# A change to a kernel

A Trainium2 kernel in Tile for eight cores. Each change is traced through the code before it is run; then its result is given, and at the end why.

## The inputs

From the reference program:

~~~python
kernel_name = 'mk_adj_ffn_d1_adj_r2_e09bed'
~~~

The reference program's inputs, by name, type and shape, before any split over the cores:

~~~text
x: bfloat16 [128, 128, 256]
adj: bfloat16 [128, 128]
L0_gnn_Wq: bfloat16 [256, 256]
L0_gnn_bq: bfloat16 [256]
L0_gnn_Wk: bfloat16 [256, 256]
L0_gnn_bk: bfloat16 [256]
L0_gnn_Wv: bfloat16 [256, 256]
L0_gnn_bv: bfloat16 [256]
L0_gnn_Wo: bfloat16 [256, 256]
L0_gnn_bo: bfloat16 [256]
L0_ffn_Wg: bfloat16 [256, 8]
L0_ffn_bg: bfloat16 [8]
L0_ffn_W1: bfloat16 [8, 256, 384]
L0_ffn_b1: bfloat16 [8, 384]
L0_ffn_W2: bfloat16 [8, 384, 256]
L0_ffn_b2: bfloat16 [8, 256]
~~~

## The kernel

This version passes the check below.

~~~python
import numpy as np
import concourse.bass as bass
from concourse import mybir
BF = mybir.dt.bfloat16
HF = mybir.dt.float16
F32 = mybir.dt.float32
I32 = mybir.dt.int32
U32 = mybir.dt.uint32
ALU = mybir.AluOpType
AF = mybir.ActivationFunctionType
AX = mybir.AxisListType
NB, D, NE, HID = 16, 256, 8, 384
SCALE = float(1.0 / np.sqrt(32.0))
DEN_SCALE = 2.0 ** -14
NSEG = 2
TPS = NB // NSEG
CAP = TPS * 128
BS = 256
NBLK = (2 * CAP - NE) // BS + NE
CAPS = CAP + BS
ROWS = NE * CAPS + BS
def input_shard_spec():
    return {"x": (("core_a", "core_b", "hbm"), None, None)}
def kernel(tc, ins, outs):
    import contextlib
    nc = tc.nc
    out = outs[0]
    g = lambda n: ins["L0_" + n]
    with contextlib.ExitStack() as st:
        st.enter_context(nc.allow_low_precision(reason="integer-valued indices and counts"))
        cst = st.enter_context(tc.sbuf_pool(name="cst", bufs=1))
        wk = st.enter_context(tc.sbuf_pool(name="wk", bufs=2))
        fk = st.enter_context(tc.sbuf_pool(name="fk", bufs=3))
        ast = st.enter_context(contextlib.ExitStack())
        pa = ast.enter_context(tc.psum_pool(name="pa", bufs=1))
        psc = pa.tile([128, 4, 2, 2, 128], F32, name="psc")
        pq = [pa.tile([128, 512], F32, name=f"pq{i}") for i in range(2)]
        pxp = pa.tile([128, 2, D], F32, name="pxp")
        ptt = pa.tile([128, 2, 512], HF, name="ptt")
        ptp = ptt[:, 0, :]
        pta = ptt[:, 1, :].rearrange("p (a n) -> p a n", a=2)
        prr = pq[1][:, 256:512]
        x_sb = cst.tile([128, NB, D], BF, name="x_sb")
        wq = cst.tile([128, 2, D], BF, name="wq")
        wkk = cst.tile([128, 2, D], BF, name="wkk")
        wv = cst.tile([128, 2, D], BF, name="wv")
        wo = cst.tile([128, 2, D], BF, name="wo")
        wg = cst.tile([128, 2, NE], BF, name="wg")
        w1 = cst.tile([128, NE * 2 * HID], BF, name="w1")
        w2 = cst.tile([128, NE * 3 * D], BF, name="w2")
        adj = cst.tile([128, 128], BF, name="adj")
        brow = cst.tile([8, 128], BF, name="brow")
        b1r = cst.tile([NE, HID], BF, name="b1r")
        bo_row = cst.tile([1, D], BF, name="bo_row")
        bg_row = cst.tile([128, NE], BF, name="bg_row")
        xr = ins["x"].rearrange("b t d -> t b d")
        nc.sync.dma_start(out=x_sb[:, 0:2, :], in_=xr[:, 0:2, :])
        nc.scalar.dma_start(out=wq[:], in_=g("gnn_Wq").rearrange("(c p) n -> p c n", p=128))
        nc.sync.dma_start(out=x_sb[:, 2:4, :], in_=xr[:, 2:4, :])
        nc.scalar.dma_start(out=wkk[:], in_=g("gnn_Wk").rearrange("(c p) n -> p c n", p=128))
        nc.sync.dma_start(out=brow[0:2, :], in_=g("gnn_bq").rearrange("(c p) -> c p", p=128))
        nc.sync.dma_start(out=brow[2:4, :], in_=g("gnn_bk").rearrange("(c p) -> c p", p=128))
        nc.sync.dma_start(out=brow[4:6, :], in_=g("gnn_bv").rearrange("(c p) -> c p", p=128))
        nc.scalar.dma_start(out=adj[:], in_=ins["adj"][:, :])
        nc.scalar.dma_start(out=wv[:], in_=g("gnn_Wv").rearrange("(c p) n -> p c n", p=128))
        nc.scalar.dma_start(out=wo[:], in_=g("gnn_Wo").rearrange("(c p) n -> p c n", p=128))
        nc.sync.dma_start(out=bo_row[:], in_=g("gnn_bo").rearrange("(o n) -> o n", o=1))
        nc.sync.dma_start(out=wg[:], in_=g("ffn_Wg").rearrange("(c p) n -> p c n", p=128))
        nc.gpsimd.dma_start(out=bg_row[:], in_=g("ffn_bg").rearrange("(o n) -> o n", o=1).to_broadcast([128, NE]))
        nc.sync.dma_start(out=x_sb[:, 4:8, :], in_=xr[:, 4:8, :])
        nc.sync.dma_start(out=b1r[:], in_=g("ffn_b1")[:, :])
        for k in range(2, 4):
            nc.sync.dma_start(out=x_sb[:, 4 * k:4 * k + 4, :], in_=xr[:, 4 * k:4 * k + 4, :])
        b2all = cst.tile([128, NE * D], BF, name="b2all")
        zt = cst.tile([128, 2 * D], HF, name="zt")
        nc.vector.memset(zt[:].bitcast(F32), 0.0)
        zin = zt[:].rearrange("p (a d) -> p a d", a=2)
        xg = [nc.dram_tensor(f"xg{s}", (ROWS, D), HF) for s in range(NSEG)]
        yg = [nc.dram_tensor(f"yg{s}", (NBLK * BS, D), HF) for s in range(NSEG)]
        def late_loads(dep):
            nc.gpsimd.tensor_copy(w1[:, 0:1], dep)
            nc.gpsimd.tensor_copy(w2[:, 0:1], dep)
            nc.gpsimd.tensor_copy(b2all[:, 0:1], dep)
            for s in range(NSEG):
                nc.sync.dma_start(out=xg[s][NE * CAPS:ROWS, :].rearrange("(p a) d -> p a d", a=2), in_=zin)
            nc.sync.dma_start(out=w1[:].rearrange("p (e c n) -> p e c n", e=NE, c=2), in_=g("ffn_W1").rearrange("e (c p) n -> p e c n", p=128))
            nc.sync.dma_start(out=w2[:].rearrange("p (e c n) -> p e c n", e=NE, c=3), in_=g("ffn_W2").rearrange("e (c p) n -> p e c n", p=128))
            nc.sync.dma_start(out=b2all[:], in_=g("ffn_b2").rearrange("(o e) n -> o (e n)", o=1).to_broadcast([128, NE * D]))
        idh = cst.tile([128, 128], HF, name="idh")
        idb = cst.tile([128, 128], BF, name="idb")
        nc.gpsimd.memset(idb[:], 1.0)
        nc.gpsimd.affine_select(out=idb[:], in_=idb[:], pattern=[[-1, 128]], compare_op=ALU.is_equal,
                                fill=0.0, base=0, channel_multiplier=1)
        nc.vector.tensor_copy(idh[:], idb[:])
        mhalf = cst.tile([128, 4], F32, name="mhalf")
        nc.gpsimd.memset(mhalf[:], -0.5)
        row1 = cst.tile([128, 128], HF, name="row1")
        nc.gpsimd.memset(row1[:], 0.0)
        nc.gpsimd.memset(row1[0:1, :], 1.0)
        bo_f = cst.tile([128, D], HF, name="bo_f")
        nc.gpsimd.memset(bo_f[:], 0.0)
        mb = cst.tile([128, 128], BF, name="mb")
        big = 1e9 / SCALE
        nc.vector.tensor_scalar(out=mb[:], in0=adj[:], scalar1=big, scalar2=-big, op0=ALU.mult, op1=ALU.add)
        ones_h = cst.tile([128, 128], HF, name="ones_h")
        nc.gpsimd.memset(ones_h[:], 1.0)
        tri = cst.tile([128, 128], HF, name="tri")
        nc.gpsimd.affine_select(out=tri[:], in_=ones_h[:], pattern=[[1, 128]], compare_op=ALU.is_gt,
                                fill=0.0, base=0, channel_multiplier=-1)
        iota_e = cst.tile([128, NE], F32, name="iota_e")
        iota_i = cst.tile([128, 64], I32, name="iota_i")
        nc.gpsimd.iota(iota_i[:, 0:NE], pattern=[[1, NE]], base=0, channel_multiplier=0)
        nc.vector.tensor_copy(iota_e[:], iota_i[:, 0:NE])
        iota_b = cst.tile([128, NBLK], F32, name="iota_b")
        nc.gpsimd.iota(iota_i[:, 8:8 + NBLK], pattern=[[1, NBLK]], base=0, channel_multiplier=0)
        nc.vector.tensor_copy(iota_b[:], iota_i[:, 8:8 + NBLK])
        iota_p = cst.tile([128, 1], F32, name="iota_p")
        nc.gpsimd.iota(iota_i[:, 40:41], pattern=[[1, 1]], base=0, channel_multiplier=1)
        nc.vector.tensor_copy(iota_p[:], iota_i[:, 40:41])
        ebase = cst.tile([128, NE], F32, name="ebase")
        nc.vector.tensor_scalar(out=ebase[:], in0=iota_e[:], scalar1=float(CAPS), scalar2=None, op0=ALU.mult)
        b256 = cst.tile([128, NBLK], F32, name="b256")
        nc.vector.tensor_scalar(out=b256[:], in0=iota_b[:], scalar1=float(BS), scalar2=None, op0=ALU.mult)
        i256 = cst.tile([128, CAP // BS], F32, name="i256")
        nc.vector.tensor_scalar(out=i256[:], in0=iota_b[:, 0:CAP // BS], scalar1=float(BS), scalar2=None, op0=ALU.mult)
        le8 = cst.tile([128, NE, NE], F32, name="le8")
        nc.vector.tensor_tensor(out=le8[:], in0=iota_e[:].unsqueeze(1).to_broadcast([128, NE, NE]),
                                in1=iota_e[:].unsqueeze(2).to_broadcast([128, NE, NE]), op=ALU.is_le)
        bT = cst.tile([128, 8], F32, name="bT")
        tb = ptp.bitcast(BF)
        nc.tensor.transpose(tb[:, 0:6], brow[0:6, :], idb[0:6, 0:6])
        nc.vector.tensor_copy(bT[:, 0:6], tb[:, 0:6])
        bvT = cst.tile([128, 2], BF, name="bvT")
        nc.vector.tensor_copy(bvT[:], tb[:, 4:6])
        pb = pq[0]
        for c in range(2):
            nc.tensor.matmul(pb[0:1, 0:D], bvT[:, c:c + 1], wo[:, c, :], start=(c == 0), stop=(c == 1))
        nc.vector.tensor_tensor(out=bo_f[0:1, :], in0=pb[0:1, 0:D], in1=bo_row[:], op=ALU.add)
        x1 = cst.tile([128, NB, D], F32, name="x1")
        oh = cst.tile([128, NB, 2, NE], HF, name="oh")
        posi = cst.tile([128, NB, 2], I32, name="posi")
        gidx = cst.tile([128, NB, 2], I32, name="gidx")
        gt = cst.tile([128, NB, 2], F32, name="gt")
        mxs = cst.tile([128, NB, 8], F32, name="mxs")
        xn = cst.tile([128, NB, D], HF, name="xn")
        v = cst.tile([128, 8, 8, 33], HF, name="v")
        nc.gpsimd.memset(v[:, :, :, 32:33], DEN_SCALE)
        def rstd(mv, n, nm):
            rs = wk.tile([128, n], F32, name="rs" + nm)
            ve = wk.tile([128, n], F32, name="ve" + nm)
            nc.vector.tensor_scalar(out=ve[:], in0=mv[:, :, 1], scalar1=1e-5, scalar2=None, op0=ALU.add)
            nc.gpsimd.tensor_tensor(out=rs[:], in0=ve[:], in1=mhalf[:, 0:n], op=ALU.pow)
            return rs
        mv1, rs1 = {}, {}
        def ln1_stats(n):
            q, j = n // 4, n % 4
            if j == 0:
                mv1[q] = wk.tile([128, 4, 2], F32, name="mva", bufs=3)
            stt = wk.tile([128, 6], F32, name="stta")
            nc.vector.bn_stats(out=stt[:], in_=x_sb[:, n, :])
            nc.vector.bn_aggr(out=mv1[q][:, j, :], in_=stt[:])
            if j == 3:
                rs1[q] = rstd(mv1[q], 4, "a")
        def ln1_apply(q):
            for j in range(4):
                nc.vector.tensor_scalar(out=xn[:, 4 * q + j, :], in0=x_sb[:, 4 * q + j, :], scalar1=mv1[q][:, j, 0:1],
                                        scalar2=rs1[q][:, j:j + 1], op0=ALU.subtract, op1=ALU.mult)
        qkv = {}
        def qkv_group(q, bk):
            xnT = wk.tile([128, 2, 512], HF, name="xnT")
            qT = wk.tile([128, 2, 512], HF, name="qT")
            kT = wk.tile([128, 2, 512], HF, name="kT")
            qkv[q] = (qT, kT)
            def tr(c):
                for j in range(4):
                    nc.tensor.transpose(ptp[:, 128 * j:128 * j + 128], xn[:, 4 * q + j, 128 * c:128 * c + 128], idh[:])
                nc.vector.tensor_copy(xnT[:, c, :], ptp)
            def proj_qk(w, dst, b0, c):
                po = bk[b0 + c]
                for k in range(2):
                    nc.tensor.matmul(po, w[:, k, 128 * c:128 * c + 128], xnT[:, k, :], start=(k == 0), stop=(k == 1))
                nc.scalar.activation(dst[:, c, :], po, AF.Identity, bias=bT[:, b0 + c:b0 + c + 1])
            def proj_v(jj):
                po = bk[4 + jj]
                for j in range(2):
                    for k in range(2):
                        nc.tensor.matmul(po[:, D * j:D * j + D], xnT[:, k, 128 * (2 * jj + j):128 * (2 * jj + j) + 128], wv[:, k, :],
                                         start=(k == 0), stop=(k == 1))
                vs = 4 * (q % 2) + 2 * jj
                nc.scalar.copy(v[:, vs:vs + 2, :, 0:32], po.rearrange("p (j h d) -> p j h d", j=2, h=8))
            return [lambda: tr(0), lambda: tr(1), lambda: proj_qk(wq, qT, 0, 0), lambda: proj_qk(wq, qT, 0, 1),
                    lambda: proj_qk(wkk, kT, 2, 0), lambda: proj_qk(wkk, kT, 2, 1), lambda: proj_v(0), lambda: proj_v(1)]
        Es = {}
        def scores(n):
            qT, kT = qkv[n // 4]
            t0, hb = 128 * (n % 4), n % 2
            for r in range(4):
                nc.tensor.matmul(psc[:, r, hb], mb[:], idb[:].unsqueeze(1).to_broadcast([128, 2, 128]),
                                 start=True, stop=False, skip_group_check=True)
            for c in range(2):
                for r in range(4):
                    nc.tensor.matmul(psc[:, r, hb, c, :], kT[32 * r:32 * r + 32, c, t0:t0 + 128],
                                     qT[32 * r:32 * r + 32, c, t0:t0 + 128], start=False,
                                     stop=(c == 1), skip_group_check=True)
            E_ = wk.tile([128, 4, 2, 128], BF, name="E_", bufs=3)
            nc.scalar.activation(E_[:], psc[:, :, hb], AF.Exp, scale=SCALE)
            Es[n] = E_
        ans = {}
        def attnv(n):
            E_ = Es.pop(n)
            hb = n % 2
            nm = psc[:, :, hb].rearrange("p r c n -> p r (c n)")[:, :, 0:66].rearrange("p r (c d) -> p r c d", c=2)
            for c in range(2):
                for r in range(4):
                    nc.tensor.matmul(nm[:, r, c, :], E_[:, r, c, :], v[:, n % 8, 4 * c + r, :], start=True, stop=True, skip_group_check=True)
            rec = wk.tile([128, 4, 2], F32, name="rec")
            nc.vector.reciprocal(rec[:], nm[:, :, :, 32])
            an = wk.tile([128, 2, 4, 32], HF, name="an", bufs=3)
            nc.vector.tensor_scalar(out=rec[:], in0=rec[:], scalar1=DEN_SCALE, scalar2=None, op0=ALU.mult)
            nc.vector.tensor_tensor(out=an[:].rearrange("p c r d -> p r c d"), in0=nm[:, :, :, 0:32],
                                    in1=rec[:].unsqueeze(3).to_broadcast([128, 4, 2, 32]), op=ALU.mult)
            ans[n] = an
        mv2s, xn2s, rss, aTs = {}, {}, {}, {}
        def proj_t(n):
            an = ans.pop(n)
            tp = pta[:, n % 2, :].rearrange("p (c n) -> p c n", c=2)
            for c in range(2):
                nc.tensor.transpose(tp[:, c, :], an[:, c].rearrange("p h d -> p (h d)"), idh[:])
            aT = wk.tile([128, 2, 128], HF, name="aT")
            nc.vector.tensor_copy(aT[:], tp)
            aTs[n] = aT
            xp = pxp[:, n % 2, :]
            nc.tensor.matmul(xp, idb[:], x_sb[:, n, :], start=True, stop=False, skip_group_check=True)
            nc.tensor.matmul(xp, row1[:], bo_f[:], start=False, stop=False, skip_group_check=True)
        def proj_o(n):
            aT = aTs.pop(n)
            xp = pxp[:, n % 2, :]
            for c in range(2):
                nc.tensor.matmul(xp, aT[:, c, :], wo[:, c, :], start=False, stop=(c == 1), skip_group_check=True)
            nc.scalar.copy(x1[:, n, :], xp)
        def ln2_stats(n):
            xp = pxp[:, n % 2, :]
            if n % 2 == 0:
                mv2s[n // 2] = wk.tile([128, 2, 2], F32, name="mvb")
            mv = mv2s[n // 2]
            stt = wk.tile([128, 6], F32, name="sttb")
            nc.vector.bn_stats(out=stt[:], in_=xp)
            nc.vector.bn_aggr(out=mv[:, n % 2, :], in_=stt[:])
            if n % 2 == 1:
                rss[n // 2] = rstd(mv, 2, "b")
        def ln2_apply(u):
            mv, rs = mv2s.pop(u), rss.pop(u)
            xn2 = wk.tile([128, 2, D], HF, name="xn2", bufs=5)
            for j in range(2):
                nc.vector.tensor_scalar(out=xn2[:, j, :], in0=x1[:, 2 * u + j, :], scalar1=mv[:, j, 0:1],
                                        scalar2=rs[:, j:j + 1], op0=ALU.subtract, op1=ALU.mult)
            xn2s[u] = xn2
        def route_t(u):
            xn2 = xn2s[u]
            tp = ptp.rearrange("p (c j n) -> p c j n", c=2, j=2)
            for c in range(2):
                for j in range(2):
                    nc.tensor.transpose(tp[:, c, j, :], xn2[:, j, 128 * c:128 * c + 128], idh[:])
            xn2T = wk.tile([128, 2, 256], HF, name="xn2T")
            nc.vector.tensor_copy(xn2T[:], tp.rearrange("p c j n -> p c (j n)"))
            xn2s[u, "T"] = xn2T
        def route_r(u):
            xn2T = xn2s.pop((u, "T"))
            rp = prr[:, 0:16].rearrange("p (j e) -> p j e", j=2)
            for j in range(2):
                for c in range(2):
                    nc.tensor.matmul(rp[:, j, :], xn2T[:, c, 128 * j:128 * j + 128], wg[:, c, :],
                                     start=(c == 0), stop=(c == 1), skip_group_check=True)
        acc_prev = [None]
        As = {}
        def route_top(u):
            t = 2 * u
            rp = prr[:, 0:16].rearrange("p (j e) -> p j e", j=2)
            s = wk.tile([128, 2, NE], F32, name="s")
            nc.vector.tensor_tensor(out=s[:], in0=rp, in1=bg_row[:].unsqueeze(1).to_broadcast([128, 2, NE]), op=ALU.add)
            ix = wk.tile([128, 2, 8], U32, name="ix")
            for j in range(2):
                nc.vector.max(out=mxs[:, t + j, :], in_=s[:, j, :])
            for j in range(2):
                nc.vector.max_index(out=ix[:, j, :], in_max=mxs[:, t + j, :], in_values=s[:, j, :])
            ixf = wk.tile([128, 2, 2], F32, name="ixf")
            nc.vector.tensor_copy(ixf[:], ix[:, :, 0:2])
            nc.vector.tensor_tensor(out=oh[:, t:t + 2], in0=iota_e[:].unsqueeze(1).unsqueeze(1).to_broadcast([128, 2, 2, NE]),
                                    in1=ixf[:].unsqueeze(3).to_broadcast([128, 2, 2, NE]), op=ALU.is_equal)
            A = wk.tile([128, 2, NE], HF, name="A")
            nc.vector.tensor_tensor(out=A[:], in0=oh[:, t:t + 2, 0, :], in1=oh[:, t:t + 2, 1, :], op=ALU.add)
            As[u] = A
        def route_rank(u):
            t = 2 * u
            A = As.pop(u)
            rk = prr[:, 16:32].rearrange("p (j e) -> p j e", j=2)
            first = t % TPS == 0
            for j in range(2):
                nc.tensor.matmul(rk[:, j, :], tri[:], A[:, j, :], start=True, stop=(first and j == 0), skip_group_check=True)
                if not first:
                    nc.tensor.matmul(rk[:, j, :], ones_h[:], acc_prev[0][:], start=False, stop=(j == 0), skip_group_check=True)
                if j == 1:
                    nc.tensor.matmul(rk[:, j, :], ones_h[:], A[:, 0, :], start=False, stop=True, skip_group_check=True)
            acc = wk.tile([128, NE], HF, name="acc", bufs=3)
            nc.gpsimd.tensor_tensor(out=acc[:], in0=A[:, 0, :], in1=A[:, 1, :], op=ALU.add)
            if not first:
                nc.gpsimd.tensor_tensor(out=acc[:], in0=acc[:], in1=acc_prev[0][:], op=ALU.add)
            acc_prev[0] = acc
        def route_pos(u):
            t = 2 * u
            rk = prr[:, 16:32].rearrange("p (j e) -> p j e", j=2)
            rkb = wk.tile([128, 2, NE], F32, name="rkb")
            nc.vector.tensor_tensor(out=rkb[:], in0=rk, in1=ebase[:].unsqueeze(1).to_broadcast([128, 2, NE]), op=ALU.add)
            tmp = wk.tile([128, 2, 2, NE], F32, name="tmp")
            nc.vector.tensor_tensor(out=tmp[:], in0=oh[:, t:t + 2], in1=rkb[:].unsqueeze(2).to_broadcast([128, 2, 2, NE]), op=ALU.mult)
            nc.vector.tensor_reduce(out=posi[:, t:t + 2, :], in_=tmp[:], axis=AX.X, op=ALU.add)
        def scatter(u, j):
            t = 2 * u
            seg = t // TPS
            for k in range(2):
                inst = nc.gpsimd.indirect_dma_start(
                    out=xg[seg][:, :], out_offset=bass.IndirectOffsetOnAxis(ap=posi[:, t + j, k:k + 1], axis=0),
                    in_=xn2s[u][:, j, :], in_offset=None)
                tc.declare_no_dep(inst.ins, group=f"sc{seg}", reason="scatters write distinct rows")
                tc.add_to_no_dep_group(f"sc{seg}", inst.ins)
        def gates(seg):
            a, b = seg * TPS, (seg + 1) * TPS
            d12 = wk.tile([128, TPS], F32, name="d12")
            nc.vector.tensor_tensor(out=d12[:], in0=mxs[:, a:b, 1], in1=mxs[:, a:b, 0], op=ALU.subtract)
            ge = wk.tile([128, TPS], F32, name="ge")
            nc.scalar.activation(ge[:], d12[:], AF.Exp)
            gp = wk.tile([128, TPS], F32, name="gp")
            nc.vector.tensor_scalar(out=gp[:], in0=ge[:], scalar1=1.0, scalar2=None, op0=ALU.add)
            nc.vector.reciprocal(gt[:, a:b, 0], gp[:])
            nc.vector.tensor_tensor(out=gt[:, a:b, 1], in0=gt[:, a:b, 0], in1=ge[:], op=ALU.mult)
        def table(seg, tabs):
            gates(seg)
            cp = prr[:, 32:40]
            nc.tensor.matmul(cp, ones_h[:], acc_prev[0][:], start=True, stop=True, skip_group_check=True)
            yield 1
            pofs = wk.tile([1, NE], I32, name="pofs")
            nc.vector.tensor_tensor(out=pofs[:], in0=cp[0:1], in1=ebase[0:1], op=ALU.add)
            _, pads = nc.values_load_multi_w_load_instructions(pofs[0:1, :], engines=[mybir.EngineType.SP], min_val=0, max_val=NE * CAPS)
            for e in range(NE):
                inst = nc.sync.dma_start(out=xg[seg][bass.ds(pads[e], BS), :].rearrange("(p a) d -> p a d", a=2), in_=zin)
                tc.declare_no_dep(inst.ins, group=f"sc{seg}", reason="pad rows lie past the scattered rows")
                tc.add_to_no_dep_group(f"sc{seg}", inst.ins)
            n256 = CAP // BS
            gtm = wk.tile([128, NE, n256], F32, name="gtm")
            nc.vector.tensor_tensor(out=gtm[:], in0=cp.unsqueeze(2).to_broadcast([128, NE, n256]),
                                    in1=i256[:].unsqueeze(1).to_broadcast([128, NE, n256]), op=ALU.is_gt)
            nbk = wk.tile([128, NE], F32, name="nbk")
            nc.vector.tensor_reduce(out=nbk[:], in_=gtm[:], axis=AX.X, op=ALU.add)
            lm = wk.tile([128, NE, NE], F32, name="lm")
            nc.vector.tensor_tensor(out=lm[:], in0=le8[:], in1=nbk[:].unsqueeze(1).to_broadcast([128, NE, NE]), op=ALU.mult)
            ends = wk.tile([128, NE], F32, name="ends")
            nc.vector.tensor_reduce(out=ends[:], in_=lm[:], axis=AX.X, op=ALU.add)
            geb = wk.tile([128, NBLK, NE], F32, name="geb")
            nc.vector.tensor_tensor(out=geb[:], in0=iota_b[:].unsqueeze(2).to_broadcast([128, NBLK, NE]),
                                    in1=ends[:].unsqueeze(1).to_broadcast([128, NBLK, NE]), op=ALU.is_ge)
            ebk = wk.tile([128, NBLK], F32, name="ebk")
            nc.vector.tensor_reduce(out=ebk[:], in_=geb[:], axis=AX.X, op=ALU.add)
            voff = wk.tile([128, NE], F32, name="voff")
            nc.vector.tensor_scalar(out=voff[:], in0=nbk[:], scalar1=-float(BS), scalar2=float(CAPS), op0=ALU.mult, op1=ALU.add)
            nc.vector.tensor_tensor(out=geb[:], in0=geb[:], in1=voff[:].unsqueeze(1).to_broadcast([128, NBLK, NE]), op=ALU.mult)
            off = wk.tile([128, NBLK], F32, name="off")
            nc.vector.tensor_reduce(out=off[:], in_=geb[:], axis=AX.X, op=ALU.add)
            nc.vector.tensor_tensor(out=off[:], in0=off[:], in1=b256[:], op=ALU.add)
            tbl = wk.tile([1, 3, NBLK], I32, name="tbl")
            nc.vector.tensor_scalar(out=tbl[:, 0, :], in0=off[0:1, :], scalar1=float(NE * CAPS), scalar2=None, op0=ALU.min)
            nc.vector.tensor_scalar(out=tbl[:, 1, :], in0=ebk[0:1, :], scalar1=float(NE - 1), scalar2=768.0, op0=ALU.min, op1=ALU.mult)
            nc.vector.tensor_scalar(out=tbl[:, 2, :], in0=ebk[0:1, :], scalar1=float(NE - 1), scalar2=float(D), op0=ALU.min, op1=ALU.mult)
            ohb = wk.tile([NE, NBLK], BF, name="ohb")
            nc.vector.tensor_scalar(out=ohb[:], in0=ebk[0:NE, :], scalar1=iota_p[0:NE, :], scalar2=None, op0=ALU.is_equal)
            yield 1
            bps = prr[:, 48:48 + 3 * NBLK].rearrange("p (c b) -> p c b", c=3)
            for c in range(3):
                nc.tensor.matmul(bps[:, c, :], b1r[:, 128 * c:128 * c + 128], ohb[:], start=True, stop=True, skip_group_check=True)
            yield 1
            bias = wk.tile([128, 3, NBLK], F32, name="bias")
            nc.vector.tensor_copy(bias[:], bps)
            dl = wk.tile([128, NE], F32, name="dl")
            nc.vector.tensor_tensor(out=dl[:], in0=ends[:], in1=nbk[:], op=ALU.subtract)
            nc.vector.scalar_tensor_tensor(out=dl[:], in0=dl[:], scalar=float(BS), in1=ebase[:], op0=ALU.mult, op1=ALU.subtract)
            a, b = seg * TPS, (seg + 1) * TPS
            dm = wk.tile([128, TPS, 2, NE], F32, name="dm")
            nc.vector.tensor_tensor(out=dm[:], in0=oh[:, a:b], in1=dl[:].unsqueeze(1).unsqueeze(1).to_broadcast([128, TPS, 2, NE]), op=ALU.mult)
            dr = wk.tile([128, TPS, 2], F32, name="dr")
            nc.vector.tensor_reduce(out=dr[:], in_=dm[:], axis=AX.X, op=ALU.add)
            nc.vector.tensor_tensor(out=gidx[:, a:b, :], in0=dr[:], in1=posi[:, a:b, :], op=ALU.add)
            _, offs = nc.values_load_multi_w_load_instructions(tbl[0:1, 0, :], engines=[mybir.EngineType.SP], min_val=0, max_val=NE * CAPS)
            tabs.append((offs, tbl, bias))
        def table_regs(offs, tbl, bias):
            _, wofs = nc.values_load_multi_w_load_instructions(tbl[0:1, 1, :], engines=[mybir.EngineType.PE], min_val=0, max_val=(NE - 1) * 768)
            _, eids = nc.values_load_multi_w_load_instructions(tbl[0:1, 2, :], engines=[mybir.EngineType.DVE], min_val=0, max_val=(NE - 1) * D)
            return offs, wofs, eids, bias
        def block(seg, b, offs, wofs, eids, bias):
            xb = fk.tile([128, 2, D], HF, name="xb", bufs=5)
            nc.sync.dma_start(out=xb[:], in_=xg[seg][bass.ds(offs[b], BS), :].rearrange("(j p) d -> p j d", p=128))
            tp = pf.tile([128, 2, 2, 128], HF, name="tpb")
            for c in range(2):
                for j in range(2):
                    nc.tensor.transpose(tp[:, c, j, :], xb[:, j, 128 * c:128 * c + 128], idh[:])
            xT = fk.tile([128, 2, 256], HF, name="xT")
            nc.vector.tensor_copy(xT[:], tp[:].rearrange("p c j n -> p c (j n)"))
            hT = fk.tile([128, 3, 256], HF, name="hT")
            ps = pf.tile([128, 4, 256], F32, name="ps1")
            for c in range(3):
                for k in range(2):
                    nc.tensor.matmul(ps[:, c, :], w1[:, bass.ds(wofs[b] + (k * HID + 128 * c), 128)], xT[:, k, :],
                                     start=(k == 0), stop=(k == 1))
                nc.scalar.activation(hT[:, c, :], ps[:, c, :], AF.Gelu, bias=bias[:, c, b:b + 1])
            yp = pf.tile([128, 2, D], F32, name="yp")
            for j in range(2):
                for c in range(3):
                    nc.tensor.matmul(yp[:, j, :], hT[:, c, 128 * j:128 * j + 128], w2[:, bass.ds(wofs[b] + c * D, D)],
                                     start=(c == 0), stop=(c == 2))
            yb = fk.tile([128, 2, D], HF, name="yb")
            nc.vector.tensor_tensor(out=yb[:], in0=yp[:], in1=b2all[:, bass.ds(eids[b], D)].unsqueeze(1).to_broadcast([128, 2, D]), op=ALU.add)
            nc.sync.dma_start(out=yg[seg][BS * b:BS * b + BS, :].rearrange("(j p) d -> p j d", p=128), in_=yb[:])
        def combine(q):
            seg = 4 * q // TPS
            ob = fk.tile([128, 4, D], BF, name="ob", bufs=4)
            for j in range(4):
                t = 4 * q + j
                ys = []
                for k in range(2):
                    y = fk.tile([128, D], HF, name=f"y{k}")
                    nc.gpsimd.indirect_dma_start(out=y[:], out_offset=None, in_=yg[seg][:, :],
                                                 in_offset=bass.IndirectOffsetOnAxis(ap=gidx[:, t, k:k + 1], axis=0))
                    ys.append(y)
                nc.vector.scalar_tensor_tensor(out=x1[:, t, :], in0=ys[0][:], scalar=gt[:, t, 0:1], in1=x1[:, t, :],
                                               op0=ALU.mult, op1=ALU.add)
                nc.vector.scalar_tensor_tensor(out=ob[:, j, :], in0=ys[1][:], scalar=gt[:, t, 1:2], in1=x1[:, t, :],
                                               op0=ALU.mult, op1=ALU.add)
            dst = cst.tile([128, 8, 4, D], BF, name=f"ev{q}")
            with tc.collective(replica_groups=[list(range(8))], shared_outs=[dst[:]], sems=1) as cc:
                (recv,) = cc.sems
                cc.remote_dma_broadcast_einops(dst[:], ob[:], remote_sem=recv, repeat="R p j f -> S p R j f")
                cc.wait_inc(recv, 16, acquire=[dst[:]])
            for r in range(8):
                eng = nc.sync if r % 2 == 0 else nc.scalar
                eng.dma_start(out=out[16 * r + 4 * q:16 * r + 4 * q + 4].rearrange("b t d -> t b d"), in_=dst[:, r])
        for i in range(14):
            nc.tensor.matmul(pq[1][:], zt[:, 0:128], zt[:], start=True, stop=True)
        for n in range(4):
            ln1_stats(n)
        ln1_apply(0)
        ms = st.enter_context(contextlib.ExitStack())
        ms.enter_context(tc.manual_schedule(engines={mybir.EngineType.PE, mybir.EngineType.Activation, mybir.EngineType.DVE, mybir.EngineType.Pool}))
        banks0 = [psc[:, r].rearrange("p b c n -> p (b c n)") for r in range(4)] + [pq[0][:], pxp[:].rearrange("p a n -> p (a n)")]
        for i, f in enumerate(qkv_group(0, banks0)):
            f()
            if i == 2:
                late_loads(qkv[0][0][:, 0, 0:1])
            if 2 <= i < 6:
                ln1_stats(i + 2)
        scores(0)
        ln1_apply(1)
        tabs = []
        pend = []
        gens = []
        NU = NB // 2
        for n in range(NB + 7):
            m = n - 1
            odd = n % 2 == 1
            if n % 4 == 0 and n // 4 + 1 < 4:
                if n // 4 + 1 >= 2:
                    ln1_apply(n // 4 + 1)
                pend = qkv_group(n // 4 + 1, [pq[0][:]] * 6)
            if 0 <= m < NB:
                proj_t(m)
            for ge in list(gens):
                if next(ge, 0) == 0:
                    gens.remove(ge)
            if odd:
                u = (n - 7) // 2
                if 0 <= u < NU:
                    route_pos(u)
                    scatter(u, 0)
                    scatter(u, 1)
                    if (2 * u + 2) % TPS == 0:
                        gens.append(table(u // (TPS // 2), tabs))
                u = (n - 3) // 2
                if 0 <= u < NU:
                    ln2_apply(u)
            else:
                u = (n - 4) // 2
                if 0 <= u < NU:
                    route_t(u)
                u = (n - 6) // 2
                if 0 <= u < NU:
                    route_rank(u)
            if n < NB:
                attnv(n)
            if pend:
                pend.pop(0)()
            if 0 <= m < NB:
                proj_o(m)
                ln2_stats(m)
            if n + 1 < NB:
                scores(n + 1)
            if n + 8 < NB:
                ln1_stats(n + 8)
            if pend:
                pend.pop(0)()
            if odd:
                u = (n - 5) // 2
                if 0 <= u < NU:
                    route_top(u)
            else:
                u = (n - 4) // 2
                if 0 <= u < NU:
                    route_r(u)
        while gens:
            for ge in list(gens):
                if next(ge, 0) == 0:
                    gens.remove(ge)
        ms.close()
        ast.close()
        pf = st.enter_context(tc.psum_pool(name="pf", bufs=2, reuse_waits="tile"))
        tabs[0] = table_regs(*tabs[0])
        for b in range(NBLK):
            if b == 6:
                tabs[1] = table_regs(*tabs[1])
            block(0, b, *tabs[0])
        for q in range(2):
            combine(q)
        for b in range(NBLK):
            block(1, b, *tabs[1])
        for q in range(2, 4):
            combine(q)
~~~

## The check

Each version is built for the chip and then run in the instruction-level simulator with its race detector on. The run must end, and the outputs must be finite and agree with the reference within bounds. A version can fail by a data race, a semaphore race, a deadlock, NaN or inf, wrong values, a read of memory that it has not written, or a refusal by the build. The simulator fills memory that was never written with NaN and refuses most reads of bytes that still belong to an earlier tile. Tile gives a tile its slot at its first write; tiles of one tag take their slots in the order in which the code first writes them, while other ready work may be reordered; a deadlock over slots is found when the kernel is built.

## Change 1, to the kernel above

~~~diff
--- before.py
+++ after.py
@@ -33,13 +33,12 @@
         fk = st.enter_context(tc.sbuf_pool(name="fk", bufs=3))
         ast = st.enter_context(contextlib.ExitStack())
         pa = ast.enter_context(tc.psum_pool(name="pa", bufs=1))
-        psc = pa.tile([128, 4, 2, 2, 128], F32, name="psc")
-        pq = [pa.tile([128, 512], F32, name=f"pq{i}") for i in range(2)]
+        psc = [pa.tile([128, 2, 2, 128], F32, name=f"psc{r}") for r in range(4)]
+        pq = pa.tile([128, 512], F32, name="pq")
+        pn = pa.tile([128, 512], F32, name="pn")
         pxp = pa.tile([128, 2, D], F32, name="pxp")
-        ptt = pa.tile([128, 2, 512], HF, name="ptt")
-        ptp = ptt[:, 0, :]
-        pta = ptt[:, 1, :].rearrange("p (a n) -> p a n", a=2)
-        prr = pq[1][:, 256:512]
+        ptp = pa.tile([128, 512], HF, name="ptp")
+        prr = pn[:, 320:512]
         x_sb = cst.tile([128, NB, D], BF, name="x_sb")
         wq = cst.tile([128, 2, D], BF, name="wq")
         wkk = cst.tile([128, 2, D], BF, name="wkk")
@@ -127,12 +126,12 @@
         nc.vector.tensor_tensor(out=le8[:], in0=iota_e[:].unsqueeze(1).to_broadcast([128, NE, NE]),
                                 in1=iota_e[:].unsqueeze(2).to_broadcast([128, NE, NE]), op=ALU.is_le)
         bT = cst.tile([128, 8], F32, name="bT")
-        tb = ptp.bitcast(BF)
+        tb = ptp[:].bitcast(BF)
         nc.tensor.transpose(tb[:, 0:6], brow[0:6, :], idb[0:6, 0:6])
         nc.vector.tensor_copy(bT[:, 0:6], tb[:, 0:6])
         bvT = cst.tile([128, 2], BF, name="bvT")
         nc.vector.tensor_copy(bvT[:], tb[:, 4:6])
-        pb = pq[0]
+        pb = pq
         for c in range(2):
             nc.tensor.matmul(pb[0:1, 0:D], bvT[:, c:c + 1], wo[:, c, :], start=(c == 0), stop=(c == 1))
         nc.vector.tensor_tensor(out=bo_f[0:1, :], in0=pb[0:1, 0:D], in1=bo_row[:], op=ALU.add)
@@ -152,29 +151,41 @@
             nc.gpsimd.tensor_tensor(out=rs[:], in0=ve[:], in1=mhalf[:, 0:n], op=ALU.pow)
             return rs
         mv1, rs1 = {}, {}
+        def run(*gs):
+            gs = list(gs)
+            while gs:
+                for x in list(gs):
+                    if next(x, 0) == 0:
+                        gs.remove(x)
+        def seq(*gs):
+            for x in gs:
+                yield from x
         def ln1_stats(n):
             q, j = n // 4, n % 4
             if j == 0:
                 mv1[q] = wk.tile([128, 4, 2], F32, name="mva", bufs=3)
-            stt = wk.tile([128, 6], F32, name="stta")
+            stt = wk.tile([128, 6], F32, name="stta", bufs=4)
             nc.vector.bn_stats(out=stt[:], in_=x_sb[:, n, :])
+            yield 1
             nc.vector.bn_aggr(out=mv1[q][:, j, :], in_=stt[:])
-            if j == 3:
-                rs1[q] = rstd(mv1[q], 4, "a")
+        def ln1_fin(q):
+            rs1[q] = rstd(mv1[q], 4, "a")
         def ln1_apply(q):
             for j in range(4):
                 nc.vector.tensor_scalar(out=xn[:, 4 * q + j, :], in0=x_sb[:, 4 * q + j, :], scalar1=mv1[q][:, j, 0:1],
                                         scalar2=rs1[q][:, j:j + 1], op0=ALU.subtract, op1=ALU.mult)
+                yield 1
         qkv = {}
-        def qkv_group(q, bk):
+        def qkv_group(q, bk=None):
             xnT = wk.tile([128, 2, 512], HF, name="xnT")
             qT = wk.tile([128, 2, 512], HF, name="qT")
             kT = wk.tile([128, 2, 512], HF, name="kT")
             qkv[q] = (qT, kT)
+            bk = bk or [pq[:]] * 6
             def tr(c):
                 for j in range(4):
                     nc.tensor.transpose(ptp[:, 128 * j:128 * j + 128], xn[:, 4 * q + j, 128 * c:128 * c + 128], idh[:])
-                nc.vector.tensor_copy(xnT[:, c, :], ptp)
+                nc.vector.tensor_copy(xnT[:, c, :], ptp[:])
             def proj_qk(w, dst, b0, c):
                 po = bk[b0 + c]
                 for k in range(2):
@@ -191,63 +202,69 @@
             return [lambda: tr(0), lambda: tr(1), lambda: proj_qk(wq, qT, 0, 0), lambda: proj_qk(wq, qT, 0, 1),
                     lambda: proj_qk(wkk, kT, 2, 0), lambda: proj_qk(wkk, kT, 2, 1), lambda: proj_v(0), lambda: proj_v(1)]
         Es = {}
-        def scores(n):
-            qT, kT = qkv[n // 4]
-            t0, hb = 128 * (n % 4), n % 2
+        def scores(u):
+            qT, kT = qkv[u // 2]
+            o = 256 * (u % 2)
             for r in range(4):
-                nc.tensor.matmul(psc[:, r, hb], mb[:], idb[:].unsqueeze(1).to_broadcast([128, 2, 128]),
+                nc.tensor.matmul(psc[r][:], mb[:], idb[:].unsqueeze(1).to_broadcast([128, 4, 128]),
                                  start=True, stop=False, skip_group_check=True)
+            E_ = wk.tile([128, 4, 2, 2, 128], BF, name="E_")
+            for b in range(2):
+                t0 = o + 128 * b
+                for c in range(2):
+                    for r in range(4):
+                        nc.tensor.matmul(psc[r][:, b, c, :], kT[32 * r:32 * r + 32, c, t0:t0 + 128],
+                                         qT[32 * r:32 * r + 32, c, t0:t0 + 128], start=False,
+                                         stop=(b == 1 and c == 1), skip_group_check=True)
+            for r in range(4):
+                nc.scalar.activation(E_[:, r], psc[r][:], AF.Exp, scale=SCALE)
+            Es[u] = E_
+        ans = {}
+        nm = pn[:, 0:264].rearrange("p (h d) -> p h d", h=8)
+        def attnv_mm(u, b):
+            E_ = Es[u]
             for c in range(2):
                 for r in range(4):
-                    nc.tensor.matmul(psc[:, r, hb, c, :], kT[32 * r:32 * r + 32, c, t0:t0 + 128],
-                                     qT[32 * r:32 * r + 32, c, t0:t0 + 128], start=False,
-                                     stop=(c == 1), skip_group_check=True)
-            E_ = wk.tile([128, 4, 2, 128], BF, name="E_", bufs=3)
-            nc.scalar.activation(E_[:], psc[:, :, hb], AF.Exp, scale=SCALE)
-            Es[n] = E_
-        ans = {}
-        def attnv(n):
-            E_ = Es.pop(n)
-            hb = n % 2
-            nm = psc[:, :, hb].rearrange("p r c n -> p r (c n)")[:, :, 0:66].rearrange("p r (c d) -> p r c d", c=2)
-            for c in range(2):
-                for r in range(4):
-                    nc.tensor.matmul(nm[:, r, c, :], E_[:, r, c, :], v[:, n % 8, 4 * c + r, :], start=True, stop=True, skip_group_check=True)
-            rec = wk.tile([128, 4, 2], F32, name="rec")
-            nc.vector.reciprocal(rec[:], nm[:, :, :, 32])
-            an = wk.tile([128, 2, 4, 32], HF, name="an", bufs=3)
-            nc.vector.tensor_scalar(out=rec[:], in0=rec[:], scalar1=DEN_SCALE, scalar2=None, op0=ALU.mult)
-            nc.vector.tensor_tensor(out=an[:].rearrange("p c r d -> p r c d"), in0=nm[:, :, :, 0:32],
-                                    in1=rec[:].unsqueeze(3).to_broadcast([128, 4, 2, 32]), op=ALU.mult)
-            ans[n] = an
+                    h = 4 * c + r
+                    nc.tensor.matmul(nm[:, h, :], E_[:, r, b, c, :], v[:, (2 * u + b) % 8, h, :], start=True, stop=True)
+        def attnv_n(u, b):
+            if b == 0:
+                ans[u] = wk.tile([128, 2, 8, 32], HF, name="an")
+            rec = wk.tile([128, 8], F32, name="rec")
+            nc.vector.reciprocal(rec[:], nm[:, :, 32])
+            nc.vector.scalar_tensor_tensor(out=ans[u][:, b], in0=nm[:, :, 0:32], scalar=DEN_SCALE,
+                                           in1=rec[:].unsqueeze(2).to_broadcast([128, 8, 32]), op0=ALU.mult, op1=ALU.mult)
         mv2s, xn2s, rss, aTs = {}, {}, {}, {}
-        def proj_t(n):
-            an = ans.pop(n)
-            tp = pta[:, n % 2, :].rearrange("p (c n) -> p c n", c=2)
-            for c in range(2):
-                nc.tensor.transpose(tp[:, c, :], an[:, c].rearrange("p h d -> p (h d)"), idh[:])
-            aT = wk.tile([128, 2, 128], HF, name="aT")
-            nc.vector.tensor_copy(aT[:], tp)
-            aTs[n] = aT
-            xp = pxp[:, n % 2, :]
-            nc.tensor.matmul(xp, idb[:], x_sb[:, n, :], start=True, stop=False, skip_group_check=True)
-            nc.tensor.matmul(xp, row1[:], bo_f[:], start=False, stop=False, skip_group_check=True)
-        def proj_o(n):
-            aT = aTs.pop(n)
-            xp = pxp[:, n % 2, :]
-            for c in range(2):
-                nc.tensor.matmul(xp, aT[:, c, :], wo[:, c, :], start=False, stop=(c == 1), skip_group_check=True)
-            nc.scalar.copy(x1[:, n, :], xp)
-        def ln2_stats(n):
-            xp = pxp[:, n % 2, :]
-            if n % 2 == 0:
-                mv2s[n // 2] = wk.tile([128, 2, 2], F32, name="mvb")
-            mv = mv2s[n // 2]
-            stt = wk.tile([128, 6], F32, name="sttb")
-            nc.vector.bn_stats(out=stt[:], in_=xp)
-            nc.vector.bn_aggr(out=mv[:, n % 2, :], in_=stt[:])
-            if n % 2 == 1:
-                rss[n // 2] = rstd(mv, 2, "b")
+        tpj = ptp[:].rearrange("p (j c n) -> p j c n", j=2, c=2)
+        def proj_t(u):
+            an = ans[u]
+            for j in range(2):
+                for c in range(2):
+                    nc.tensor.transpose(tpj[:, j, c, :], an[:, j, 4 * c:4 * c + 4, :].rearrange("p h d -> p (h d)"), idh[:])
+        def proj_e(u):
+            aT = wk.tile([128, 2, 2, 128], HF, name="aT")
+            nc.vector.tensor_copy(aT[:], tpj)
+            aTs[u] = aT
+        def proj_x(u):
+            nc.tensor.matmul(pxp[:], idb[:], x_sb[:, 2 * u:2 * u + 2, :], start=True, stop=False, skip_group_check=True)
+            nc.tensor.matmul(pxp[:], row1[:], bo_f[:].unsqueeze(1).to_broadcast([128, 2, D]), start=False, stop=False, skip_group_check=True)
+        def proj_o(u):
+            aT = aTs.pop(u)
+            for j in range(2):
+                for c in range(2):
+                    nc.tensor.matmul(pxp[:, j, :], aT[:, j, c, :], wo[:, c, :], start=False, stop=(j == 1 and c == 1), skip_group_check=True)
+            nc.scalar.copy(x1[:, 2 * u:2 * u + 2, :], pxp[:])
+        def ln2_stats(u):
+            mv = wk.tile([128, 2, 2], F32, name="mvb")
+            mv2s[u] = mv
+            stt = wk.tile([128, 2, 6], F32, name="sttb")
+            for j in range(2):
+                nc.vector.bn_stats(out=stt[:, j, :], in_=pxp[:, j, :])
+                yield 1
+            for j in range(2):
+                nc.vector.bn_aggr(out=mv[:, j, :], in_=stt[:, j, :])
+                yield 1
+            rss[u] = rstd(mv, 2, "b")
         def ln2_apply(u):
             mv, rs = mv2s.pop(u), rss.pop(u)
             xn2 = wk.tile([128, 2, D], HF, name="xn2", bufs=5)
@@ -257,16 +274,17 @@
             xn2s[u] = xn2
         def route_t(u):
             xn2 = xn2s[u]
-            tp = ptp.rearrange("p (c j n) -> p c j n", c=2, j=2)
+            tp = ptp[:].rearrange("p (c j n) -> p c j n", c=2, j=2)
             for c in range(2):
                 for j in range(2):
                     nc.tensor.transpose(tp[:, c, j, :], xn2[:, j, 128 * c:128 * c + 128], idh[:])
+        def route_e(u):
             xn2T = wk.tile([128, 2, 256], HF, name="xn2T")
-            nc.vector.tensor_copy(xn2T[:], tp.rearrange("p c j n -> p c (j n)"))
+            nc.vector.tensor_copy(xn2T[:], ptp[:].rearrange("p (c n) -> p c n", c=2))
             xn2s[u, "T"] = xn2T
         def route_r(u):
             xn2T = xn2s.pop((u, "T"))
-            rp = prr[:, 0:16].rearrange("p (j e) -> p j e", j=2)
+            rp = pxp[:, 0, 0:16].rearrange("p (j e) -> p j e", j=2)
             for j in range(2):
                 for c in range(2):
                     nc.tensor.matmul(rp[:, j, :], xn2T[:, c, 128 * j:128 * j + 128], wg[:, c, :],
@@ -275,25 +293,30 @@
         As = {}
         def route_top(u):
             t = 2 * u
-            rp = prr[:, 0:16].rearrange("p (j e) -> p j e", j=2)
+            rp = pxp[:, 0, 0:16].rearrange("p (j e) -> p j e", j=2)
             s = wk.tile([128, 2, NE], F32, name="s")
             nc.vector.tensor_tensor(out=s[:], in0=rp, in1=bg_row[:].unsqueeze(1).to_broadcast([128, 2, NE]), op=ALU.add)
+            yield 1
             ix = wk.tile([128, 2, 8], U32, name="ix")
             for j in range(2):
                 nc.vector.max(out=mxs[:, t + j, :], in_=s[:, j, :])
+            yield 1
             for j in range(2):
                 nc.vector.max_index(out=ix[:, j, :], in_max=mxs[:, t + j, :], in_values=s[:, j, :])
+            yield 1
             ixf = wk.tile([128, 2, 2], F32, name="ixf")
             nc.vector.tensor_copy(ixf[:], ix[:, :, 0:2])
+            yield 1
             nc.vector.tensor_tensor(out=oh[:, t:t + 2], in0=iota_e[:].unsqueeze(1).unsqueeze(1).to_broadcast([128, 2, 2, NE]),
                                     in1=ixf[:].unsqueeze(3).to_broadcast([128, 2, 2, NE]), op=ALU.is_equal)
+            yield 1
             A = wk.tile([128, 2, NE], HF, name="A")
             nc.vector.tensor_tensor(out=A[:], in0=oh[:, t:t + 2, 0, :], in1=oh[:, t:t + 2, 1, :], op=ALU.add)
             As[u] = A
         def route_rank(u):
             t = 2 * u
             A = As.pop(u)
-            rk = prr[:, 16:32].rearrange("p (j e) -> p j e", j=2)
+            rk = prr[:, 0:16].rearrange("p (j e) -> p j e", j=2)
             first = t % TPS == 0
             for j in range(2):
                 nc.tensor.matmul(rk[:, j, :], tri[:], A[:, j, :], start=True, stop=(first and j == 0), skip_group_check=True)
@@ -308,11 +331,13 @@
             acc_prev[0] = acc
         def route_pos(u):
             t = 2 * u
-            rk = prr[:, 16:32].rearrange("p (j e) -> p j e", j=2)
+            rk = prr[:, 0:16].rearrange("p (j e) -> p j e", j=2)
             rkb = wk.tile([128, 2, NE], F32, name="rkb")
             nc.vector.tensor_tensor(out=rkb[:], in0=rk, in1=ebase[:].unsqueeze(1).to_broadcast([128, 2, NE]), op=ALU.add)
+            yield 1
             tmp = wk.tile([128, 2, 2, NE], F32, name="tmp")
             nc.vector.tensor_tensor(out=tmp[:], in0=oh[:, t:t + 2], in1=rkb[:].unsqueeze(2).to_broadcast([128, 2, 2, NE]), op=ALU.mult)
+            yield 1
             nc.vector.tensor_reduce(out=posi[:, t:t + 2, :], in_=tmp[:], axis=AX.X, op=ALU.add)
         def scatter(u, j):
             t = 2 * u
@@ -337,7 +362,6 @@
             gates(seg)
             cp = prr[:, 32:40]
             nc.tensor.matmul(cp, ones_h[:], acc_prev[0][:], start=True, stop=True, skip_group_check=True)
-            yield 1
             pofs = wk.tile([1, NE], I32, name="pofs")
             nc.vector.tensor_tensor(out=pofs[:], in0=cp[0:1], in1=ebase[0:1], op=ALU.add)
             _, pads = nc.values_load_multi_w_load_instructions(pofs[0:1, :], engines=[mybir.EngineType.SP], min_val=0, max_val=NE * CAPS)
@@ -442,80 +466,88 @@
                 eng = nc.sync if r % 2 == 0 else nc.scalar
                 eng.dma_start(out=out[16 * r + 4 * q:16 * r + 4 * q + 4].rearrange("b t d -> t b d"), in_=dst[:, r])
         for i in range(14):
-            nc.tensor.matmul(pq[1][:], zt[:, 0:128], zt[:], start=True, stop=True)
-        for n in range(4):
-            ln1_stats(n)
-        ln1_apply(0)
+            nc.tensor.matmul(pq[:], zt[:, 0:128], zt[:], start=True, stop=True)
+        run(*[ln1_stats(n) for n in range(4)])
+        ln1_fin(0)
+        run(ln1_apply(0))
         ms = st.enter_context(contextlib.ExitStack())
         ms.enter_context(tc.manual_schedule(engines={mybir.EngineType.PE, mybir.EngineType.Activation, mybir.EngineType.DVE, mybir.EngineType.Pool}))
-        banks0 = [psc[:, r].rearrange("p b c n -> p (b c n)") for r in range(4)] + [pq[0][:], pxp[:].rearrange("p a n -> p (a n)")]
-        for i, f in enumerate(qkv_group(0, banks0)):
+        bank = lambda t: t[:].rearrange("p b c n -> p (b c n)")
+        g0 = qkv_group(0, [pq[:], pn[:], pxp[:].rearrange("p a n -> p (a n)"), bank(psc[3]), pq[:], pn[:]])
+        for i, f in enumerate(g0[:6]):
             f()
             if i == 2:
                 late_loads(qkv[0][0][:, 0, 0:1])
-            if 2 <= i < 6:
-                ln1_stats(i + 2)
         scores(0)
-        ln1_apply(1)
-        tabs = []
-        pend = []
-        gens = []
+        for f in g0[6:]:
+            f()
+        run(*[ln1_stats(n) for n in range(4, 8)])
+        ln1_fin(1)
+        run(ln1_apply(1))
+        tabs, gens = [], []
         NU = NB // 2
-        for n in range(NB + 7):
-            m = n - 1
-            odd = n % 2 == 1
-            if n % 4 == 0 and n // 4 + 1 < 4:
-                if n // 4 + 1 >= 2:
-                    ln1_apply(n // 4 + 1)
-                pend = qkv_group(n // 4 + 1, [pq[0][:]] * 6)
-            if 0 <= m < NB:
-                proj_t(m)
-            for ge in list(gens):
+        pc = []
+        nop = lambda: None
+        def step(lst):
+            for ge in list(lst):
                 if next(ge, 0) == 0:
-                    gens.remove(ge)
-            if odd:
-                u = (n - 7) // 2
-                if 0 <= u < NU:
-                    route_pos(u)
-                    scatter(u, 0)
-                    scatter(u, 1)
-                    if (2 * u + 2) % TPS == 0:
-                        gens.append(table(u // (TPS // 2), tabs))
-                u = (n - 3) // 2
-                if 0 <= u < NU:
-                    ln2_apply(u)
-            else:
-                u = (n - 4) // 2
-                if 0 <= u < NU:
-                    route_t(u)
-                u = (n - 6) // 2
-                if 0 <= u < NU:
-                    route_rank(u)
-            if n < NB:
-                attnv(n)
-            if pend:
-                pend.pop(0)()
-            if 0 <= m < NB:
-                proj_o(m)
-                ln2_stats(m)
-            if n + 1 < NB:
-                scores(n + 1)
-            if n + 8 < NB:
-                ln1_stats(n + 8)
-            if pend:
-                pend.pop(0)()
-            if odd:
-                u = (n - 5) // 2
-                if 0 <= u < NU:
-                    route_top(u)
-            else:
-                u = (n - 4) // 2
-                if 0 <= u < NU:
-                    route_r(u)
+                    lst.remove(ge)
+        none = lambda: iter(())
+        for u in range(NU + 3):
+            gq = u // 2 + 1
+            even = u % 2 == 0
+            if even:
+                pc = qkv_group(gq, [pq[:], pn[:], pq[:], pq[:], pn[:], pq[:]]) if gq < NB // 4 else [nop] * 8
+            live = lambda w: 0 <= w < NU
+            if live(u):
+                attnv_mm(u, 0)
+            if live(u - 1):
+                proj_t(u - 1)
+            if live(u):
+                attnv_n(u, 0)
+            if live(u - 1):
+                proj_e(u - 1)
+            if live(u + 1):
+                scores(u + 1)
+            if live(u - 2):
+                ln2_apply(u - 2)
+            if even:
+                pc[0]()
+            if live(u):
+                attnv_mm(u, 1)
+                attnv_n(u, 1)
+            if live(u - 1):
+                proj_x(u - 1)
+            if even:
+                pc[1]()
+            if live(u - 1):
+                proj_o(u - 1)
+            if live(u - 3):
+                route_rank(u - 3)
+            if live(u - 2):
+                route_t(u - 2)
+            run(route_pos(u - 3) if live(u - 3) else none(), ln2_stats(u - 1) if live(u - 1) else none())
+            if live(u - 2):
+                route_e(u - 2)
+            if live(u - 3):
+                scatter(u - 3, 0)
+                scatter(u - 3, 1)
+            pc[2 if even else 5]()
+            if live(u - 2):
+                route_r(u - 2)
+            pc[3 if even else 6]()
+            fill = none()
+            if gq + 1 < NB // 4:
+                fill = seq(*[ln1_stats(4 * (gq + 1) + i) for i in range(4)]) if even else ln1_apply(gq + 1)
+            run(route_top(u - 2) if live(u - 2) else none(), fill)
+            if even and gq + 1 < NB // 4:
+                ln1_fin(gq + 1)
+            pc[4 if even else 7]()
+            if live(u - 3) and (2 * (u - 3) + 2) % TPS == 0:
+                gens.append(table((u - 3) // (TPS // 2), tabs))
+            step(gens)
         while gens:
-            for ge in list(gens):
-                if next(ge, 0) == 0:
-                    gens.remove(ge)
+            step(gens)
         ms.close()
         ast.close()
         pf = st.enter_context(tc.psum_pool(name="pf", bufs=2, reuse_waits="tile"))
~~~

### Trace

1. The diff, in order.
 - PSUM: `psc` becomes four one-bank tiles; `pq[0]` and `pq[1]` become `pq` and `pn`; `pxp` stays; `ptt` becomes `ptp`; `prr` becomes `pn[:, 320:512]`.
 - `tb` and `pb` are renamed views.
 - `ln1_stats`, `ln1_apply`, `ln2_stats`, `route_top` and `route_pos` become generators; `stta` gets 4 slots; `ln1_fin` is split off.
 - `qkv_group`'s bank list `bk` becomes optional.
 - `scores(u)` handles two batches, with `E_` at 2 slots.
 - `attnv_mm`/`attnv_n` put `nm` in `pn[:, 0:264]`.
 - `proj_t/e/x/o` work on pairs through `ptp` and `pxp`.
 - `route_t/e/r` use `ptp` and `pxp[:, 0, 0:16]`; rank moves to `prr[:, 0:16]`.
 - `table` loses its first `yield 1`.
 - The prologue and the main loop are rewritten with a new order of `pc[...]`.

2. Banks. Each `psc` tile is 2·2·128·4 = 2048 B, one bank, so four banks. `pq`, `pn` and `pxp` are 2048 B each. `ptp` is 1024 B padded to a bank. The total is 8 of 8, so it fits. `prr` has 192 columns; NBLK = 2040//256 + 8 = 15, so `bps` ends at 48 + 45 = 93, inside. `nm` ends at 264, before 320.

3. Operands. The mask matmul in `scores` has rhs [128, 4, 128] and out [128, 2, 2, 128], both 512 columns, which is one bank's worth. The printed lines do not show whether the builder compares dims or counts; the streamed counts agree. `attnv_n` has one tensor input from PSUM (`nm`) and one from SBUF (`rec`). The Trainium skill's page "PSUM — Partial Sum Buffer" allows at most one PSUM tensor input to a VectorE instruction, so this is legal.

4. Accumulation in shared banks. Does `start=True` of one group destroy another's partial sum? In `psc[r]`, the mask matmul starts the whole bank and the four score matmuls add with `start=False`; nothing else targets that bank in between. In `pxp`, `proj_x` starts, `pc[1]` touches `ptp` only, and `proj_o` adds. In `pn`, rank's j = 0 group finishes before j = 1 starts. The skill's PSUM page says a first matmul clears bits, not data, so `nm` starts leave finished rank or `bps` columns readable. Closed.

5. Overwrites of `pn`. `proj_qk(wq, qT, 0, 1)` and `proj_v(0)` overwrite all 512 columns. At even u, `pc[3]` comes after `route_pos(u-3)` has read rank and after `attnv_n(u, 1)` has read `nm`. At odd u, `pc[6]` is likewise after both. `table(0)` is first appended at u = 6, where gq = 4 and `pc` is eight `nop`s, so `cp` and `bps` are not overwritten by projections.

6. `ptp` and `pxp`. At u = 2: `proj_t(1)`, `proj_e(1)`, `pc[0]`, `pc[1]`, `route_t(0)`, `route_e(0)`. Each transpose group is evacuated before the next writes. `pxp` is read by the copy in `proj_o(1)` and by `ln2_stats(1)` before `route_r(0)` overwrites 16 columns; `route_top(0)` reads those before the next `proj_x`. Every write has its reader in place.

7. Slots under the manual schedule. `E_` has 2 slots: `scores(u+1)` needs the slot of u-1, whose last reader `attnv_mm(u-1, 1)` is in the previous trip. `an` needs u-2, last read by `proj_t(u-2)` in the previous trip. `stta` has four tiles live across one `run`, with 4 slots. No wait on a later instruction is found here.

8. LN1 chain. Groups 0 and 1 are made in the prologue. At u = 0, gq + 1 = 2: stats and `ln1_fin(2)`; at u = 1, `ln1_apply(2)`; at u = 2, `pc[0]` transposes `xn` of group 2. At u = 2 and 3 the same is done for group 3. Writers come first.

9. The q/k/v chain: are all halves of `qT` and `kT` written before `scores` reads them? The list is tr0, tr1, q0, q1, k0, k1, v0, v1, indices 0 to 7. An even trip runs `pc[0]`, `pc[1]`, `pc[2]`, `pc[3]`, `pc[4]`. An odd trip runs 5, 6, 7 through `pc[2 if even else 5]()` and its successors.
 - Prologue: `g0[:6]` writes both halves of group 0, then `scores(0)`. Good.
 - u = 0: `scores(1)` reads `qkv[0]`. Good. `pc` is group 1; by the end q0, q1 and k0 are written. `kT[:, 1, :]` of group 1 is not.
 - u = 1: `scores(2)` reads `qkv[2 // 2]`, group 1. In the loop body `if live(u + 1): scores(u + 1)` stands well above `pc[2 if even else 5]()`. Its loop `for c in range(2)` reads `kT[32 * r:32 * r + 32, c, t0:t0 + 128]` with c = 1. The sole writer, `proj_qk(wkk, kT, 2, 1)`, is `pc[5]`, later in the same trip.

10. Can anything save that read? PE and Activation are under `tc.manual_schedule`, and Tile derives dependencies from trace order, so the read gains no wait on the later write; the write waits on the read instead. Hence this is ordered, not a race, and no cycle. The tile already has its slot, from the k0 write. `kT` has two slots in `wk`; group 0 took one and group 1 takes the other, so the c = 1 half has no earlier writer under this tag.

11. Later trips. At u = 3, `scores(4)` reads group 2's `kT[:, 1, :]`, on the slot group 0 held: bytes of an earlier tile. At u = 5, `scores(6)` does the same with group 3. `v` is fine: `pc[6]` and `pc[7]` at u = 1 precede `attnv_mm(2, 0)` at u = 2.

12. Weighing. Layout, accumulation, slot and LN1 suspicions close. The fault of step 9 is certain on every schedule: `scores(2)` consumes an unwritten half of `kT`. The simulator's fill there is NaN, which would travel through `Exp`, so NaN is the rival label; the root event, repeated at u = 3 on bytes of an earlier tile, is a read of bytes its tile has not written. The forecast is failure by such a read.

Verdict before the run: it reads memory that it has not written, or goes out of bounds (chance of passing: 4 in 100).

### Result

The version read memory that it had not written, or went out of bounds.

~~~text
concourse.bass_interp.WorkerFailure: Worker process crashed during simulation: 1 (exit code 1), 2 (exit code 1), 3 (exit code 1), 4 (exit code 1), 5 (exit code 1), 6 (exit code 1), 7 (exit code 1), 8 (exit code 1)
Worker 1 raised RuntimeError: Attempt to read data for sbuf tensor kT_328 (id: 67) accessed memory that's uninitialized
(The other workers' errors are in this exception's `raised`, and on stderr.)
~~~

## Trying a fix

Step 9 found this fault: `kT_328` is a tile of the `kT` tag, whose c = 1 half `scores(u + 1)` reads at odd u before `pc[5]` writes it. Running `pc[5]` before `scores` on odd trips cures u = 1, 3 and 5 alike.

~~~diff
--- before.py
+++ after.py
@@ -508,4 +508,6 @@
             if live(u - 1):
                 proj_e(u - 1)
+            if not even:
+                pc[5]()
             if live(u + 1):
                 scores(u + 1)
@@ -533,5 +535,6 @@
                 scatter(u - 3, 0)
                 scatter(u - 3, 1)
-            pc[2 if even else 5]()
+            if even:
+                pc[2]()
             if live(u - 2):
                 route_r(u - 2)
~~~

Both halves of `kT` now precede `scores(2)`, `scores(4)` and `scores(6)`, and `xnT` is complete since the even trip. `pc[5]` uses `pq`, last read by the activation of `pc[4]`, which is traced earlier, so the move adds no cycle, bank or slot. On trips without a group it is a `nop`. `v` still comes before its readers. What remains is a second fault in the rewritten loop that the early stop hid; none shows in the orders of `pn`, `ptp` and `pxp`. Chance of passing: 88 in 100.

The patched version passed the check.

The pass confirms that both halves of `kT` now precede `scores(2)`, `scores(4)` and `scores(6)`, and the check finds no second fault behind the first; the patched version was not run on a chip. The patch cures the fault. It gives up only the late place of the `pc[5]` projection: on odd trips its matmuls and its activation now stand ahead of the score matmuls and their `Exp`. The rest of the change stays.

## Why change 1 failed

The rule that decides the case is that Tile orders accesses as traced, so a read needs its writer above it in the code; it comes from the code order and the message. A chip would be harmed: the code would form scores from stale SBUF bytes (not run). The kernel before the change was protected by its pace: it had popped index 5 by the end of n = 2, before `scores(4)` at n = 3.

The trace in hindsight. The forecast was right. Step 9 decided it, by listing closure indices per trip; step 10 closed the rival ideas of a race and of a missing slot. The bank total of 8, NBLK = 15 and the `bps` end at column 93 recount correctly. The result settles step 12's rival: the simulator refused the read instead of letting NaN travel on. Step 3 left open whether the builder accepts the mask matmul's shape; the run reached simulation, so it was accepted. The failing run stopped before it could show step 11's later reads, at u = 3 and u = 5; in the patched version `pc[5]` stands before `scores(u + 1)` in those trips too.

To carry over. When a software-pipelined loop is regrouped into larger units, list for each trip which producer closures have been issued above the first consumer of each half of a tile, especially where one consumer call reads all halves at once.
